# A change to a kernel

A Trainium2 kernel in raw Bass. Each change is traced through the code before it is run; then its result is given, and at the end why.

## The inputs

From the reference program:

~~~python
kernel_name = 'mk_seq_preln_d1_jaxref_r4_5b5533'
_drawn_inputs = setup_inputs
def setup_inputs(seed: int=0):
    np.random.seed(seed)
    _w = jnp.asarray
    def _L0_attn_setup():
        import jax, jax.numpy as jnp
        import numpy as np
        H = 16
        def _pairwise_l2(pos):
            sq = jnp.sum((pos[:, :, None, :] - pos[:, None, :, :]) ** 2, axis=-1)
            safe = jnp.where(sq > 0, sq, 1.0)
            return jnp.where(sq > 0, jnp.sqrt(safe), 0.0)
        key = jax.random.key(seed)
        ks = jax.random.split(key, 12)
        B, S, D = (2, 512, 256)
        init = lambda k, shape: jax.random.normal(k, shape, dtype=jnp.float32) * 0.02
        return {'x': jax.random.normal(ks[0], (B, S, D), dtype=jnp.float32), 'wq': init(ks[1], (D, D)), 'bq': init(ks[2], (D,)), 'wk': init(ks[3], (D, D)), 'bk': init(ks[4], (D,)), 'wv': init(ks[5], (D, D)), 'bv': init(ks[6], (D,)), 'wo': init(ks[7], (D, D)), 'bo': init(ks[8], (D,)), 'w3d': init(ks[9], (3, D)), 'b3d': init(ks[10], (3,))}
    _L0_attn_in = _L0_attn_setup()
    def _L0_ffn_setup():
        import jax, jax.numpy as jnp
        import numpy as np
        import math
        D_IN = 256
        FEATURES = (1024, 1024, 256)
        BATCH, SEQ = (8, 512)
        def _conn_dense(kernel_bool, x):
            w = jnp.where(kernel_bool, jnp.float32(1.0), jnp.float32(-1.0))
            return x @ w
        key = jax.random.key(seed)
        kx, kk0, kk1, kk2 = jax.random.split(key, 4)
        x = jax.random.normal(kx, (BATCH, SEQ, D_IN), dtype=jnp.float32)
        k0 = jax.random.randint(kk0, (2 * D_IN, FEATURES[0]), 0, 2).astype(jnp.bool_)
        k1 = jax.random.randint(kk1, (FEATURES[0], FEATURES[1]), 0, 2).astype(jnp.bool_)
        k2 = jax.random.randint(kk2, (FEATURES[1], FEATURES[2]), 0, 2).astype(jnp.bool_)
        s0 = jnp.asarray(1.0 / math.sqrt(2 * D_IN), dtype=jnp.float32)
        s1 = jnp.asarray(1.0 / math.sqrt(FEATURES[0]), dtype=jnp.float32)
        s2 = jnp.asarray(1.0 / math.sqrt(FEATURES[1]), dtype=jnp.float32)
        return {'x': x, 'k0': k0, 'k1': k1, 'k2': k2, 's0': s0, 's1': s1, 's2': s2}
    _L0_ffn_in = _L0_ffn_setup()
    _d = {'L0_attn_x': _L0_attn_in['x'], 'L0_attn_wq': _L0_attn_in['wq'], 'L0_attn_bq': _L0_attn_in['bq'], 'L0_attn_wk': _L0_attn_in['wk'], 'L0_attn_bk': _L0_attn_in['bk'], 'L0_attn_wv': _L0_attn_in['wv'], 'L0_attn_bv': _L0_attn_in['bv'], 'L0_attn_wo': _L0_attn_in['wo'], 'L0_attn_bo': _L0_attn_in['bo'], 'L0_attn_w3d': _L0_attn_in['w3d'], 'L0_attn_b3d': _L0_attn_in['b3d'], 'L0_ffn_k0': _L0_ffn_in['k0'], 'L0_ffn_k1': _L0_ffn_in['k1'], 'L0_ffn_k2': _L0_ffn_in['k2'], 'L0_ffn_s0': _L0_ffn_in['s0'], 'L0_ffn_s1': _L0_ffn_in['s1'], 'L0_ffn_s2': _L0_ffn_in['s2']}
    _x0 = _d['L0_attn_x']
    _d['L0_attn_x'] = jax.random.normal(jax.random.fold_in(jax.random.key(seed), 1), (8, 512, 256), dtype=_x0.dtype)
    del _x0
    return _d
def setup_inputs(seed=0):
    import zlib
    import numpy as np
    out = dict(_drawn_inputs(seed))
    spreads = {}
    factors = {'L0_attn_wv': 4.824,
     'L0_attn_bv': 8.0,
     'L0_attn_wo': 4.188,
     'L0_attn_bo': 3.003,
     'L0_attn_w3d': 8.0,
     'L0_attn_b3d': 8.0}
    for name, (base, spread) in spreads.items():
        noise = np.random.default_rng([zlib.crc32(name.encode()), seed]).standard_normal(out[name].shape)
        drawn = base * np.exp(spread * noise) if base else spread * noise
        out[name] = jnp.asarray(drawn.astype(out[name].dtype))
    for name, factor in factors.items():
        out[name] = (out[name] * factor).astype(out[name].dtype)
    return out
~~~

## The kernel

This version passes the check below. Parts that the changes do not touch are left out, as marked.

~~~python
from contextlib import ExitStack
import concourse.bass as bass
from concourse import mybir
ALU = mybir.AluOpType
ACT = mybir.ActivationFunctionType
F32 = mybir.dt.float32
F16 = mybir.dt.float16
BF16 = mybir.dt.bfloat16
U8 = mybir.dt.uint8
I32 = mybir.dt.int32
AX_X = mybir.AxisListType.X
P = 128
HEADS = 16
EPS = 1e-5
TINY = 2.0 ** -100
XN_SCALE = 2.0 ** 10
W0_SCALE = 2.0 ** -4
W1_SCALE = 2.0 ** -10
OUT_SCALE = 2.0 ** 4 * 4.0
W_SCALE = 2.0 ** 14
V_SCALE = 2.0 ** 6
E_SCALE = 2.0 ** 15
FBANKS = 3
def block_kernel(nc, x, wv, bv, wo, bo, w3d, b3d, k0, k1, k2, s0, s1, s2, out):
    BATCHES, SEQ, D = x.shape
    FF = k1.shape[0]
    NT = SEQ // P
    ND = D // P
    NF = FF // P
    COORDS = w3d.shape[0]
    PARTS = 3
    SCORE_SCALE = 1.0 / (D // HEADS) ** 0.5
    USES = 2 * NF + NT // 2
    VC = D + COORDS
    ROW = [sum(SEQ - j * P for j in range(kt)) for kt in range(NT)]
    NS = ROW[-1] + SEQ - (NT - 1) * P
    NS_OPS = NT * COORDS
    W1_ON_POOL = NF - 2
    KEY_ORDER = [*range(1, NT), 0]
    CHUNKS = [(SEQ, NS), (0, SEQ)]
    assert USES % FBANKS == 0 and FF == k0.shape[1] and k0.shape[0] == 2 * D
    with ExitStack() as ctx:
        def sb(name, shape, dt):
            return ctx.enter_context(nc.sbuf_tensor(name, shape, dt))
        def psum(name, shape, dt=F32):
            return ctx.enter_context(nc.psum_tensor(name, shape, dt))
        def sem(name):
            return ctx.enter_context(nc.semaphore(name))
# ... lines 49 to 63 left out
        bv_wide = sb("bv_wide", [P, ND, P], F32)
        wo_t = sb("wo_t", [P, ND, D], F32)
        wvo = sb("wvo", [P, 2, ND, VC], F16)
        bo_wide = sb("bo_wide", [P, D], F32)
        v_bias = sb("v_bias", [P, D], F32)
# ... lines 69 to 71 left out
        magnitudes = sb("magnitudes", [P, 2], F32)
        w_factors = sb("w_factors", [P, 3], F32)
        out_factor = sb("out_factor", [P, 2], F32)
        k0_bits = sb("k0_bits", [P, 2 * ND, FF], U8)
        k1_bits = sb("k1_bits", [P, NF, FF], U8)
        k2_bits = sb("k2_bits", [P, NF, D], U8)
        w0_diff = sb("w0_diff", [P, ND, FF], F16)
        w0 = sb("w0", [P, ND, FF], F16)
        w1 = sb("w1", [P, NF, FF], F16)
        w2 = sb("w2", [P, NF, D], F16)
        x_in = sb("x_in", [P, NT, D], F32)
        x_keep = sb("x_keep", [P, NT, D], F32)
        stats1 = sb("stats1", [P, NT, 6], F32)
# ... lines 85 to 118 left out
        fbank = [psum(f"fbank{i}", [P, 512]) for i in range(FBANKS)]
        coord_bank = [psum(f"coord_bank{c}", [P, SEQ]) for c in range(COORDS)]
        mbank = [psum(f"mbank{i}", [P, 512]) for i in range(2)]
        early_turn_banks = fbank[1:3]
# ... lines 123 to 128 left out
        k0_loaded = sem("k0_loaded")
        k1_loaded = sem("k1_loaded")
        k2_loaded = sem("k2_loaded")
# ... lines 132 to 139 left out
        wvo_summed = sem("wvo_summed")
# ... lines 141 to 146 left out
        powers_known = sem("powers_known")
        weights_hi_made = sem("weights_hi_made")
        w3d_made = sem("w3d_made")
        wvo_made = sem("wvo_made")
        v_bias_made = sem("v_bias_made")
        signs_made = sem("signs_made")
        factors_made = sem("factors_made")
        out_factor_made = sem("out_factor_made")
        w0_diffed = sem("w0_diffed")
        w0_made = sem("w0_made")
        w1_made = sem("w1_made")
        w2_made = sem("w2_made")
        x_loaded = sem("x_loaded")
        keep_loaded = sem("keep_loaded")
        stats1_done = sem("stats1_done")
# ... lines 162 to 177 left out
        coords_spread = sem("coords_spread")
        squares_done = sem("squares_done")
        early_diff_done = sem("early_diff_done")
        early_squares_done = sem("early_squares_done")
# ... lines 182 to 197 left out
        xn2_done = sem("xn2_done")
# ... lines 199 to 201 left out
        bank_summed = sem("bank_summed")
        relu_hi_done = sem("relu_hi_done")
        bank_free = sem("bank_free")
        y_stored = sem("y_stored")
        block = ctx.enter_context(nc.Block())
        def squares_before(i):
            return i * NS_OPS - NT
        def tokens(dram, i):
            return dram[i].rearrange("(t p) d -> p t d", p=P)
        def spread(vector):
            return vector.rearrange("(a n) -> a n", a=1).to_broadcast([P, vector.shape[0]])
        @block.sync
        def _(sp):
            def load_x(i):
                if not (isinstance(i, int) and i == 0):
                    sp.wait_ge(xn1_done, i * NT)
                sp.dma_start(x_in[:, :, :], tokens(x, i)).then_inc(x_loaded, 16)
            def load_keep(i):
                if not (isinstance(i, int) and i == 0):
                    sp.wait_ge(biased, i * NT)
                sp.dma_start(x_keep[:, :, :], tokens(x, i)).then_inc(keep_loaded, 16)
            def move_x1(i):
                sp.dma_start(x1_cur[:, :, :], x1_new[:, :, :]).then_inc(x1_moved, 16)
            def store_y(n):
                for half in range(2):
                    sp.wait_ge(bank_free, n * USES + 2 * NF + half + 1 + FBANKS)
                    t = 2 * half
                    sp.dma_start(tokens(out, n)[:, t:t + 2, :], y[:, t:t + 2, :]).then_inc(y_stored, 16)
# ... lines 230 to 244 left out
            def body(n, keep, ahead):
                if ahead:
                    load_x(n + 3)
                if keep:
                    load_keep(n + 2)
                store_y(n)
                sp.wait_ge(y_stored, n * 32 + 32)
                sp.wait_ge(x1_done, n * NT + 2 * NT)
                move_x1(n + 1)
# ... lines 254 to 260 left out
        def _(pool):
            def rstd1_of(i):
                pool.wait_ge(ve1_done, i * 1 + 1)
                nc.gpsimd.tensor_tensor(rstd1[:, :], ve1[:, :], neg_half[:, :], ALU.pow).then_inc(rstd1_done, 1)
            def rstd2_of(i):
                pool.wait_ge(ve2_done, i * 1 + 1)
                nc.gpsimd.tensor_tensor(rstd2[:, :], ve2[:, :], neg_half[:, :], ALU.pow).then_inc(rstd2_done, 1)
            def mask(i):
                for kt in KEY_ORDER:
                    pool.wait_ge(exp_done, i * 2 + (2 if kt == 0 else 1))
                    diagonal = probs[:, ROW[kt]:ROW[kt] + P]
                    nc.gpsimd.tensor_tensor(diagonal, diagonal, causal[:, :], ALU.mult).then_inc(masked, 1)
            def bias_x(i):
                pool.wait_ge(keep_loaded, i * 16 + 16)
                if not (isinstance(i, int) and i == 0):
                    pool.wait_ge(x1_done, i * NT)
                for t in range(NT):
                    nc.gpsimd.tensor_tensor(x_biased[:, t, :], x_keep[:, t, :], v_bias[:, :], ALU.add)\
                        .then_inc(biased, 1)
            nc.gpsimd.memset(ident[:, :], 0.0).then_inc(filled, 1)
            nc.gpsimd.memset(neg_half[:, :], -0.5).then_inc(filled, 1)
            nc.gpsimd.memset(causal[:, :], 1.0).then_inc(filled, 1)
            nc.gpsimd.memset(pick[:, :, :], 0.0).then_inc(filled, 1)
            pool.wait_ge(filled, 1)
            nc.gpsimd.affine_select(out=ident[:, :], in_=ident[:, :], compare_op=ALU.not_equal, fill=1.0, base=0,
                                    pattern=[[-1, P]], channel_multiplier=1).then_inc(ident_made, 1)
            pool.wait_ge(ident_made, 1)
            nc.gpsimd.tensor_copy(identb[:, :], ident[:, :]).then_inc(ident_made, 1)
            rstd1_of(0)
            pool.wait_ge(filled, 4)
            nc.gpsimd.affine_select(out=causal[:, :], in_=causal[:, :], compare_op=ALU.is_ge, fill=0.0, base=0,
                                    pattern=[[1, P]], channel_multiplier=-1).then_inc(consts_made, 1)
            for part in range(PARTS):
                pool.wait_ge(consts_made, 1 + part)
                nc.gpsimd.affine_select(out=pick[:, :, :], in_=pick[:, :, :], compare_op=ALU.not_equal, fill=1.0,
                                        base=-COORDS * part, pattern=[[-1, COORDS], [0, P]],
                                        channel_multiplier=1).then_inc(consts_made, 1)
            pool.wait_ge(k1_loaded, 16)
            pool.wait_ge(factors_made, 3)
            for c in range(W1_ON_POOL):
                nc.gpsimd.tensor_scalar(w1[:, c, :], k1_bits[:, c, :], w_factors[:, 1:2], w_factors[:, 2:3],
                                        ALU.mult, ALU.add).then_inc(w1_made, 1)
            rstd1_of(1)
            pool.wait_ge(v_bias_made, 1)
            bias_x(0)
            mask(0)
            rstd2_of(0)
            pool.wait_ge(k2_loaded, 16)
            nc.gpsimd.tensor_scalar(w2[:, :, :], k2_bits[:, :, :], 2.0, -1.0, ALU.mult, ALU.add).then_inc(w2_made, 1)
            def body(n, ahead):
                if ahead:
                    rstd1_of(n + 2)
                mask(n + 1)
                bias_x(n + 1)
                rstd2_of(n + 1)
# ... lines 316 to 319 left out
        def _(act):
            def xn1_hi(i, banks=mbank):
                for c in range(ND):
                    act.wait_ge(xn1_turned, i * ND + c + 1)
                    if c == 0 and not (isinstance(i, int) and i == 0):
                        act.wait_ge(v_summed, i * NT)
                    nc.scalar.activation(xn1_t[:, 0, c, :], banks[c][:, :], ACT.Copy).then_inc(xn1_t_hi_done, 1)
            def v_hi(i, t, banks=2 * mbank):
                act.wait_ge(v_summed, i * NT + t + 1)
                if t == 0 and not (isinstance(i, int) and i == 0):
                    act.wait_ge(attn_summed, i * NT)
                nc.scalar.activation(v[:, 0, t, 0:D], banks[t][:, 0:D], ACT.Copy,
                                     scale=V_SCALE / (XN_SCALE * W_SCALE)).then_inc(v_hi_done, 1)
            def pos_t_out(i):
                act.wait_ge(pos_turned, i * 1 + 1)
                if not (isinstance(i, int) and i == 0):
                    act.wait_ge(coords_spread, i * 1)
                pt = mbank[0][0:PARTS * COORDS, 0:SEQ // 2].bitcast(BF16)
                nc.scalar.activation(pos_t[:, :], pt, ACT.Copy).then_inc(pos_t_done, 1)
            def squares(i, kt, coords=range(COORDS)):
                if kt == NT - 1 and 0 in coords:
                    act.wait_ge(coords_spread, i * 1 + 1)
                    act.wait_ge(pos_neg_done, i * 1 + 1)
                    if not (isinstance(i, int) and i == 0):
                        act.wait_ge(sum_xyz_done, i * 2)
                n = SEQ - kt * P
                for c in coords:
                    nc.scalar.activation(square[:, c, ROW[kt]:ROW[kt] + n], coord_bank[c][:, kt * P:SEQ],
                                         ACT.Square, bias=pos_neg[:, kt, c:c + 1]).then_inc(squares_done, 1)
            def distance(i, h):
                act.wait_ge(sum_xyz_done, i * 2 + h + 1)
                a, b = CHUNKS[h]
                nc.scalar.activation(dist[:, a:b], sum_xyz[:, a:b], ACT.Sqrt).then_inc(dist_done, 1)
            def exponent(i, h):
                act.wait_ge(dist_done, i * 2 + h + 1)
                if h == 0 and not (isinstance(i, int) and i == 0):
                    act.wait_ge(probs_done, i * NT)
                a, b = CHUNKS[h]
                nc.scalar.activation(probs[:, a:b], dist[:, a:b], ACT.Exp, scale=-SCORE_SCALE).then_inc(exp_done, 1)
            def probs_high(i):
                for j, kt in enumerate(KEY_ORDER):
                    act.wait_ge(masked, i * NT + j + 1)
                    if j == 0 and not (isinstance(i, int) and i == 0):
                        act.wait_ge(attn_summed, i * NT)
                    row = slice(ROW[kt], ROW[kt] + SEQ - kt * P)
                    nc.scalar.activation(probs_hi[:, row], probs[:, row], ACT.Copy, scale=E_SCALE)\
                        .then_inc(probs_hi_done, 1)
            def h_hi(i):
                for c in range(ND):
                    act.wait_ge(xn2_turned, i * ND + c + 1)
                    nc.scalar.activation(h_t[:, 0, c, :], mbank[c][:, :], ACT.Copy).then_inc(h_hi_done, 1)
            def relu_hi(n, use):
                act.wait_ge(bank_summed, n * USES + use + 1)
                r = r0 if use < NF else r1
                nc.scalar.activation(r[:, 0, use % NF, :], fbank[use % FBANKS][:, :], ACT.Relu)\
                    .then_inc(relu_hi_done, 1)
            act.dma_start(small_rows[0:COORDS * ND, :], w3d.rearrange("c (a p) -> (c a) p", p=P))\
                .then_inc(small_loaded, 16)
            act.dma_start(small_rows[COORDS * ND:, :], bv.rearrange("(a p) -> a p", p=P)).then_inc(small_loaded, 16)
            act.dma_start(b3d_wide[:, :], spread(b3d)).then_inc(rows_loaded, 16)
            for c in range(ND):
                act.wait_ge(wo_turned, c + 1)
                nc.scalar.activation(wo_t[:, c, :], mbank[c][:, 0:D], ACT.Copy).then_inc(wo_t_made, 1)
            xn1_hi(0)
            pos_t_out(0)
            for kt in (3, 2, 1):
                squares(0, kt, range(COORDS - 1))
            for c in range(ND):
                act.wait_ge(powers_known, 2)
                nc.scalar.activation(wvo[:, 0, c, 0:D], fbank[1 + c][:, 0:D], ACT.Copy, scale=factors[:, 0, 0:1])\
                    .then_inc(weights_hi_made, 1)
            squares(0, 0, range(COORDS - 1))
            distance(0, 0)
            distance(0, 1)
            v_hi(0, 0)
            v_hi(0, 1)
            exponent(0, 0)
            v_hi(0, 2)
            exponent(0, 1)
            v_hi(0, 3)
            probs_high(0)
            xn1_hi(1, early_turn_banks)
            act.wait_ge(k1_loaded, 16)
            act.wait_ge(factors_made, 3)
            for c in range(W1_ON_POOL, NF):
                nc.scalar.activation(w1[:, c, :], k1_bits[:, c, :], ACT.Identity, bias=w_factors[:, 2:3],
                                     scale=w_factors[:, 1:2]).then_inc(w1_made, 1)
            for t in range(NT):
                v_hi(1, t, early_v_banks)
            h_hi(0)
            def body(n, attention, ahead):
                relu_hi(n, 0)
                relu_hi(n, 1)
                if attention:
                    pos_t_out(n + 1)
                relu_hi(n, 2)
                relu_hi(n, 3)
                relu_hi(n, 4)
                for m, c in ((5, 0), (6, 1), (7, 2)):
                    if attention:
                        squares(n + 1, NT - 1, [c])
                    relu_hi(n, m)
                if attention:
                    squares(n + 1, 2)
                    squares(n + 1, 1)
                    squares(n + 1, 0)
                relu_hi(n, NF)
                if attention:
                    distance(n + 1, 0)
                    distance(n + 1, 1)
                relu_hi(n, NF + 1)
                if attention:
                    exponent(n + 1, 0)
                    exponent(n + 1, 1)
                relu_hi(n, NF + 2)
                if attention:
                    probs_high(n + 1)
                for m in range(3, 7):
                    relu_hi(n, NF + m)
                if ahead:
                    xn1_hi(n + 2)
                relu_hi(n, NF + 7)
                if attention:
                    h_hi(n + 1)
                if ahead:
                    for t in range(NT):
                        v_hi(n + 2, t)
# ... lines 447 to 451 left out
        def _(dve):
# ... lines 453 to 466 left out
            def ln1(i):
                dve.wait_ge(x_loaded, i * 16 + 16)
                for t in range(NT):
                    nc.vector.bn_stats(stats1[:, t, :], x_in[:, t, :]).then_inc(stats1_done, 1)
                moments(i, stats1, stats1_done, mean1, ve1, part1, part1_done, XN_SCALE ** -2, ve1_done)
            def normalize1(i):
                dve.wait_ge(rstd1_done, i * 1 + 1)
                dve.wait_ge(part1_done, i * 5 + 5)
                if not (isinstance(i, int) and i == 0):
                    dve.wait_ge(xn1_turned, i * ND)
                for t in range(NT):
                    nc.vector.tensor_scalar(xn1[:, t, :], x_in[:, t, :], mean1[:, t:t + 1], rstd1[:, t:t + 1],
                                            ALU.subtract, ALU.mult).then_inc(xn1_done, 1)
            def xn1_lo(i, banks=mbank):
                for c in range(ND):
                    dve.wait_ge(xn1_t_hi_done, i * ND + c + 1)
                    nc.vector.tensor_tensor(xn1_t[:, 1, c, :], banks[c][:, :], xn1_t[:, 0, c, :], ALU.subtract)\
                        .then_inc(xn1_t_done, 1)
            def v_lo(i, t, banks=2 * mbank):
                dve.wait_ge(v_hi_done, i * NT + t + 1)
                nc.vector.scalar_tensor_tensor(out=v[:, 1, t, 0:D], in0=banks[t][:, 0:D],
                                               scalar=V_SCALE / (XN_SCALE * W_SCALE), in1=v[:, 0, t, 0:D],
                                               op0=ALU.mult, op1=ALU.subtract).then_inc(v_done, 1)
            def positions(i, t, sums, spread_bias, tiles):
                if t == 0 and not (isinstance(i, int) and i == 0):
                    dve.wait_ge(squares_done, squares_before(i))
                nc.vector.scalar_tensor_tensor(out=pos[:, t:t + tiles, :], in0=sums, scalar=factors[:, 1, 1:2],
                                               in1=spread_bias, op0=ALU.mult, op1=ALU.add).then_inc(pos_done, tiles)
            def positions_of(i, t, banks=2 * mbank):
                dve.wait_ge(v_summed, i * NT + t + 1)
                positions(i, t, banks[t][:, D:VC], b3d_wide[:, :], 1)
            def split_pos(i):
                dve.wait_ge(pos_done, i * NT + NT)
                nc.vector.tensor_scalar(pos_neg[:, :, :], pos[:, :, :], -1.0, None, ALU.mult).then_inc(pos_neg_done, 1)
                nc.vector.tensor_copy(pos_parts[:, :, 0, :], pos[:, :, :]).then_inc(split_done, 1)
                dve.wait_ge(split_done, i * 5 + 1)
# ... lines 503 to 506 left out
                dve.wait_ge(split_done, i * 5 + 3)
                nc.vector.tensor_tensor(pos_rest[:, 1], pos_rest[:, 0], pos_parts[:, :, 1, :], ALU.subtract)\
                    .then_inc(split_done, 1)
                dve.wait_ge(split_done, i * 5 + 4)
                nc.vector.tensor_copy(pos_parts[:, :, 2, :], pos_rest[:, 1]).then_inc(split_done, 1)
            def early_squares(kt):
                if kt == NT - 1:
                    dve.wait_ge(coords_spread, 1)
                row = slice(ROW[kt], ROW[kt] + SEQ - kt * P)
                c = COORDS - 1
                nc.vector.tensor_scalar(early_diff[:, row], coord_bank[c][:, kt * P:SEQ], pos_neg[:, kt, c:c + 1],
                                        None, ALU.add).then_inc(early_diff_done, 1)
                dve.wait_ge(early_diff_done, NT - kt)
                nc.vector.tensor_tensor(square[:, c, row], early_diff[:, row], early_diff[:, row], ALU.mult)\
                    .then_inc(early_squares_done, 1)
            def sums(i, h):
                a, b = CHUNKS[h]
                if isinstance(i, int) and i == 0:
                    dve.wait_ge(squares_done, (COORDS - 1) * (NT - (1 if h == 0 else 0)))
                    dve.wait_ge(early_squares_done, NT - (1 if h == 0 else 0))
                else:
                    dve.wait_ge(squares_done, squares_before(i) + NS_OPS - (COORDS if h == 0 else 0))
                nc.vector.scalar_tensor_tensor(out=sum_xy[:, a:b], in0=square[:, 0, a:b], scalar=TINY,
                                               in1=square[:, 1, a:b], op0=ALU.max, op1=ALU.add)\
                    .then_inc(sum_xy_done, 1)
                dve.wait_ge(sum_xy_done, i * 2 + h + 1)
                nc.vector.tensor_tensor(sum_xyz[:, a:b], sum_xy[:, a:b], square[:, 2, a:b], ALU.add)\
                    .then_inc(sum_xyz_done, 1)
            def probs_low(i):
                for j, kt in enumerate(KEY_ORDER):
                    dve.wait_ge(probs_hi_done, i * NT + j + 1)
                    row = slice(ROW[kt], ROW[kt] + SEQ - kt * P)
                    nc.vector.scalar_tensor_tensor(out=probs_lo[:, row], in0=probs[:, row], scalar=E_SCALE,
                                                   in1=probs_hi[:, row], op0=ALU.mult, op1=ALU.subtract)\
                        .then_inc(probs_done, 1)
            def residual(i, t):
                dve.wait_ge(attn_summed, i * NT + t + 1)
                nc.vector.reciprocal(rsum[:, 0, t:t + 1], mbank[t % 2][:, D:D + 1]).then_inc(rsum_done, 1)
                dve.wait_ge(rsum_done, i * 2 * NT + 2 * t + 1)
                nc.vector.tensor_scalar(rsum[:, 1, t:t + 1], rsum[:, 0, t:t + 1], factors[:, 0, 1:2], None, ALU.mult)\
                    .then_inc(rsum_done, 1)
                dve.wait_ge(biased, i * NT + t + 1)
                if t == 0 and not (isinstance(i, int) and i == 0):
                    dve.wait_ge(x1_moved, i * 16)
                dve.wait_ge(rsum_done, i * 2 * NT + 2 * t + 2)
                nc.vector.scalar_tensor_tensor(out=x1_new[:, t, :], in0=mbank[t % 2][:, 0:D],
                                               scalar=rsum[:, 1, t:t + 1], in1=x_biased[:, t, :],
                                               op0=ALU.mult, op1=ALU.add).then_inc(x1_done, 1)
            def ln2_stats(i, t):
                dve.wait_ge(x1_done, i * NT + t + 1)
                nc.vector.bn_stats(stats2[:, t, :], x1_new[:, t, :]).then_inc(stats2_done, 1)
            def ln2_var(i):
                moments(i, stats2, stats2_done, mean2, ve2, part2, part2_done, XN_SCALE ** -2, ve2_done)
# ... lines 560 to 567 left out
            def h_lo(i):
                for c in range(ND):
                    dve.wait_ge(h_hi_done, i * ND + c + 1)
                    nc.vector.tensor_tensor(h_t[:, 1, c, :], mbank[c][:, :], h_t[:, 0, c, :], ALU.subtract)\
                        .then_inc(h_done, 1)
# ... lines 573 to 588 left out
            def powers_of(j):
                dve.wait_ge(largest_turned, 2 - j)
                row = largest_row[:, j:j + 1]
                up, down = powers[:, j, 0:1], powers[:, j, 1:2]
                at = (1 - j) * 5
                nc.vector.reduce_max(row, fbank[0][0:1, 0:P], AX_X).then_inc(power_steps, 1)
                dve.wait_ge(power_steps, at + 1)
                nc.vector.tensor_scalar(row, row, TINY, None, ALU.max).then_inc(power_steps, 1)
                dve.wait_ge(power_steps, at + 2)
                nc.vector.tensor_scalar(down.bitcast(I32), row.bitcast(I32), 0xFF << 23, None, ALU.bitwise_and)\
                    .then_inc(power_steps, 1)
                dve.wait_ge(power_steps, at + 3)
                nc.vector.tensor_scalar(up.bitcast(I32), down.bitcast(I32), -1.0, float(254 << 23),
                                        ALU.mult, ALU.add).then_inc(power_steps, 1)
                dve.wait_ge(power_steps, at + 4)
                nc.vector.tensor_scalar(up, up, W_SCALE, None, ALU.mult)
                nc.vector.tensor_scalar(down, down, 1.0 / V_SCALE if j == 0 else 1.0 / (XN_SCALE * W_SCALE), None,
                                        ALU.mult).then_inc(power_steps, 1)
                dve.wait_ge(powers_spread, 2 - j)
                nc.vector.tensor_copy(factors[:, j, :], fbank[0][:, P:P + 2]).then_inc(powers_known, 1)
# ... lines 609 to 633 left out
            dve.wait_ge(signs_made, 1)
            nc.vector.tensor_scalar(signs[:, :], signs[:, :], -1.0, None, ALU.add).then_inc(signs_made, 1)
            dve.wait_ge(signs_made, 2)
            nc.vector.tensor_tensor(magnitudes[:, :], scales[:, 0:2], signs[:, :], ALU.mult).then_inc(signs_made, 1)
            nc.vector.tensor_scalar(w_factors[:, 0:1], signs[:, 0:1], 2.0 * W0_SCALE, None, ALU.mult)\
                .then_inc(factors_made, 1)
            nc.vector.tensor_scalar(w_factors[:, 1:2], signs[:, 1:2], 2.0 * W1_SCALE, None, ALU.mult)\
                .then_inc(factors_made, 1)
            nc.vector.tensor_scalar(w_factors[:, 2:3], signs[:, 1:2], -W1_SCALE, None, ALU.mult)\
                .then_inc(factors_made, 1)
            xn1_lo(0)
            dve.wait_ge(rows_loaded, 32)
# ... lines 646 to 649 left out
            for c in range(ND):
                dve.wait_ge(wvo_summed, c + 1)
                nc.vector.tensor_reduce(largest_of_tile[:, c:c + 1], fbank[1 + c][:, 0:D], AX_X, ALU.max,
                                        apply_absolute_value=True).then_inc(abs_done, 1)
            dve.wait_ge(abs_done, ND)
            nc.vector.reduce_max(largest[:, 0:1], largest_of_tile[:, :], AX_X).then_inc(largest_found, 1)
            dve.wait_ge(k0_loaded, 16)
            dve.wait_ge(factors_made, 3)
            nc.vector.tensor_tensor(w0_diff[:, :, :], k0_bits[:, 0:ND, :], k0_bits[:, ND:2 * ND, :], ALU.subtract)\
                .then_inc(w0_diffed, 1)
            dve.wait_ge(w0_diffed, 1)
            nc.vector.tensor_scalar(w0[:, :, :], w0_diff[:, :, :], w_factors[:, 0:1], None, ALU.mult)\
                .then_inc(w0_made, 1)
            early_squares(3)
            early_squares(2)
            powers_of(0)
            early_squares(1)
            sums(0, 0)
            early_squares(0)
            sums(0, 1)
            for c in range(ND):
                dve.wait_ge(weights_hi_made, c + 1)
                nc.vector.scalar_tensor_tensor(out=wvo[:, 1, c, 0:D], in0=fbank[1 + c][:, 0:D],
                                               scalar=factors[:, 0, 0:1], in1=wvo[:, 0, c, 0:D],
                                               op0=ALU.mult, op1=ALU.subtract).then_inc(wvo_made, 1)
            dve.wait_ge(wvo_summed, ND + 1)
            nc.vector.tensor_tensor(v_bias[:, :], fbank[0][:, D:2 * D], bo_wide[:, :], ALU.add)\
                .then_inc(v_bias_made, 1)
            ln1(1)
            v_lo(0, 0)
            v_lo(0, 1)
            normalize1(1)
            v_lo(0, 2)
            v_lo(0, 3)
            probs_low(0)
            xn1_lo(1, early_turn_banks)
            dve.wait_ge(signs_made, 3)
            nc.vector.scalar_tensor_tensor(out=out_factor[:, 0:1], in0=magnitudes[:, 0:1], scalar=OUT_SCALE,
                                           in1=magnitudes[:, 1:2], op0=ALU.mult, op1=ALU.mult)\
                .then_inc(out_factor_made, 1)
            dve.wait_ge(out_factor_made, 1)
            nc.vector.tensor_tensor(out_factor[:, 1:2], out_factor[:, 0:1], scales[:, 2:3], ALU.mult)\
                .then_inc(out_factor_made, 1)
            dve.wait_ge(out_factor_made, 2)
            for t in range(NT):
                residual(0, t)
                ln2_stats(0, t)
            ln2_var(0)
            for t in range(2):
                v_lo(1, t, early_v_banks)
                positions_of(1, t, early_v_banks)
            normalize2(0)
            for t in range(2, NT):
                v_lo(1, t, early_v_banks)
# ... lines 704 to 706 left out
            def body(n, attention, ahead):
                for m in range(NF):
                    relu_lo(n, m)
                if attention:
                    sums(n + 1, 0)
                relu_lo(n, NF)
                if attention:
                    sums(n + 1, 1)
                if ahead:
                    ln1(n + 2)
                relu_lo(n, NF + 1)
                if ahead:
                    normalize1(n + 2)
                relu_lo(n, NF + 2)
                if attention:
                    probs_low(n + 1)
                relu_lo(n, NF + 3)
                relu_lo(n, NF + 4)
                if attention:
                    for t in range(2):
                        residual(n + 1, t)
                        ln2_stats(n + 1, t)
                relu_lo(n, NF + 5)
                if attention:
                    for t in range(2, NT):
                        residual(n + 1, t)
                        ln2_stats(n + 1, t)
                    ln2_var(n + 1)
                relu_lo(n, NF + 6)
                if attention:
                    normalize2(n + 1)
                if ahead:
                    xn1_lo(n + 2)
                relu_lo(n, NF + 7)
                if attention:
                    h_lo(n + 1)
                finish(n, 0)
                if ahead:
                    for t in range(NT):
                        v_lo(n + 2, t)
                        positions_of(n + 2, t)
                    split_pos(n + 2)
                finish(n, 1)
# ... lines 750 to 754 left out
        def _(pe):
            def turn_xn1(i, banks=mbank):
                pe.wait_ge(xn1_done, i * NT + NT)
                for c in range(ND):
                    for t in range(NT):
                        last = nc.tensor.transpose(banks[c][:, t * P:(t + 1) * P], xn1[:, t, c * P:(c + 1) * P],
                                                   ident[:, :])
                    last.then_inc(xn1_turned, 1)
            PASSES = ((0, 0), (0, 1), (1, 0))
            def values(i, t, columns=VC, banks=2 * mbank):
                if t == 0:
                    pe.wait_ge(xn1_t_done, i * ND + ND)
                if banks[t] in banks[:t]:
                    pe.wait_ge(v_done, i * NT + t - 1)
                    if columns > D:
                        pe.wait_ge(pos_done, i * NT + t - 1)
                for c in range(ND):
                    for a, b in PASSES:
                        last = nc.tensor.matmul(banks[t][:, 0:columns], xn1_t[:, a, c, t * P:(t + 1) * P],
                                                wvo[:, b, c, 0:columns], start=(c == 0 and (a, b) == (0, 0)),
                                                stop=(c == ND - 1 and (a, b) == PASSES[-1]))
                last.then_inc(v_summed, 1)
            def turn_pos(i):
                pe.wait_ge(split_done, i * 5 + 5)
                pt = mbank[0][0:PARTS * COORDS, 0:SEQ // 2].bitcast(BF16)
                for t in range(NT):
                    last = nc.tensor.transpose(pt[:, t * P:(t + 1) * P],
                                               pos_parts[:, t].rearrange("p a c -> p (a c)"), identb[:, :])
                last.then_inc(pos_turned, 1)
            def spread_coords(i):
                pe.wait_ge(pos_t_done, i * 1 + 1)
                if not (isinstance(i, int) and i == 0):
                    pe.wait_ge(squares_done, squares_before(i))
                for c in range(COORDS):
                    last = nc.tensor.matmul(coord_bank[c][:, :], pick[:, c, :], pos_t[:, :], start=True, stop=True)
                last.then_inc(coords_spread, 1)
            def attend(i, qt):
                if qt == 0:
                    pe.wait_ge(probs_done, i * NT + NT)
                    pe.wait_ge(v_done, i * NT + NT)
                if qt >= 2:
                    pe.wait_ge(x1_done, i * NT + qt - 1)
                for kt in range(qt + 1):
                    col = ROW[kt] + (qt - kt) * P
                    for a, b in PASSES:
                        e = (probs_hi, probs_lo)[a]
                        last = nc.tensor.matmul(mbank[qt % 2][:, 0:D + 1], e[:, col:col + P], v[:, b, kt, :],
                                                start=(kt == 0 and (a, b) == (0, 0)),
                                                stop=(kt == qt and (a, b) == PASSES[-1]))
                last.then_inc(attn_summed, 1)
            def turn_xn2(i):
                pe.wait_ge(xn2_done, i * NT + NT)
                for c in range(ND):
                    for t in range(NT):
                        last = nc.tensor.transpose(mbank[c][:, t * P:(t + 1) * P], xn2[:, t, c * P:(c + 1) * P],
                                                   ident[:, :])
                    last.then_inc(xn2_turned, 1)
            def hidden(n, use, weights, source, k_tiles):
                m = use % NF
                if m or weights is w0:
                    pe.wait_ge(bank_free, n * USES + use + 1)
                for k in range(k_tiles):
# ... lines 817 to 820 left out
                    for part in range(2):
                        last = nc.tensor.matmul(fbank[use % FBANKS][:, :], weights[:, k, m * P:(m + 1) * P],
                                                source[:, part, k, :], start=(k == 0 and part == 0),
                                                stop=(k == k_tiles - 1 and part == 1))
                last.then_inc(bank_summed, 1)
            def layer0(n, m):
                hidden(n, m, w0, h_t, ND)
            def layer1(n, m):
                hidden(n, NF + m, w1, r0, NF)
            def layer2(n, half, tiles=(0, 1)):
                use = 2 * NF + half
                if half == 1 and 0 in tiles:
# ... lines 833 to 844 left out
            def turn_largest(j):
                pe.wait_ge(largest_found, 2 - j)
                nc.tensor.transpose(fbank[0][0:1, 0:P], largest[:, j:j + 1], ident[:, :]).then_inc(largest_turned, 1)
            def spread_powers(j):
                pe.wait_ge(power_steps, (2 - j) * 5)
                nc.tensor.matmul(fbank[0][:, P:P + 2], ones_row[:, :], powers[:, j, :], start=True, stop=True)\
                    .then_inc(powers_spread, 1)
            def wvo_tile(c):
                for j in range(ND):
                    last = nc.tensor.matmul(fbank[1 + c][:, 0:D], wv_rows[:, j, c * P:(c + 1) * P], wo_t[:, j, :],
                                            start=(j == 0), stop=(j == ND - 1))
                last.then_inc(wvo_summed, 1)
# ... lines 857 to 861 left out
            for c in range(ND):
                for o in range(ND):
                    last = nc.tensor.transpose(mbank[c][:, o * P:(o + 1) * P], wo_rows[:, o, c * P:(c + 1) * P],
                                               ident[:, :])
                last.then_inc(wo_turned, 1)
            turn_largest(1)
            pe.wait_ge(wo_t_made, ND)
# ... lines 869 to 875 left out
            for t in range(NT):
                at = 2 * P + t * COORDS
                for c in range(ND):
                    for a, b in PASSES:
                        last = nc.tensor.matmul(fbank[0][:, at:at + COORDS], xn1_t[:, a, c, t * P:(t + 1) * P],
                                                wvo[:, b, c, D:VC], start=(c == 0 and (a, b) == (0, 0)),
                                                stop=(c == ND - 1 and (a, b) == PASSES[-1]))
            last.then_inc(pos_summed, 1)
            wvo_tile(1)
            pe.wait_ge(ident_made, 2)
            turn_pos(0)
            pe.wait_ge(consts_made, 1 + PARTS)
            spread_coords(0)
            turn_largest(0)
            spread_powers(0)
            pe.wait_ge(bv_spread, ND)
            pe.wait_ge(powers_known, 2)
            for j in range(ND):
                last = nc.tensor.matmul(fbank[0][:, D:2 * D], bv_wide[:, j, :], wo_t[:, j, :],
                                        start=(j == 0), stop=(j == ND - 1))
            last.then_inc(wvo_summed, 1)
            pe.wait_ge(wvo_made, ND)
            pe.wait_ge(pos_t_done, 1)
            for t in range(NT):
                values(0, t, D)
            turn_xn1(1, early_turn_banks)
            for qt in range(NT):
                attend(0, qt)
            pe.wait_ge(v_bias_made, 1)
            pe.wait_ge(squares_done, squares_before(1))
            pe.wait_ge(early_squares_done, NT)
            for t in range(NT):
                values(1, t, banks=early_v_banks)
            pe.wait_ge(x1_done, NT)
            turn_xn2(0)
            pe.wait_ge(v_done, 2 * NT)
            pe.wait_ge(pos_done, 2 * NT)
            pe.wait_ge(w0_made, 1)
            pe.wait_ge(w1_made, NF)
            pe.wait_ge(w2_made, 1)
            def body(n, attention, ahead):
                layer0(n, 0)
                layer0(n, 1)
                if attention:
                    turn_pos(n + 1)
                layer0(n, 2)
                layer0(n, 3)
                if attention:
                    spread_coords(n + 1)
                for m in range(4, NF):
                    layer0(n, m)
                for m in range(0, 5):
                    layer1(n, m)
                if attention:
                    attend(n + 1, 0)
                    attend(n + 1, 1)
                layer1(n, 5)
                if attention:
                    attend(n + 1, 2)
                    attend(n + 1, 3)
                layer1(n, 6)
                if ahead:
                    pe.wait_ge(x1_done, n * NT + 2 * NT)
                    turn_xn1(n + 2)
                layer1(n, 7)
                if attention:
                    if ahead:
                        pe.wait_ge(xn1_t_done, n * ND + 3 * ND)
                    turn_xn2(n + 1)
                layer2(n, 0)
                if ahead:
                    pe.wait_ge(h_done, n * ND + 2 * ND)
                    values(n + 2, 0)
                    values(n + 2, 1)
                layer2(n, 1, [0])
                if ahead:
                    values(n + 2, 2)
                    values(n + 2, 3)
                layer2(n, 1, [1])
# ... lines 955 to 958 left out
INPUTS = ["L0_attn_x", "L0_attn_wv", "L0_attn_bv", "L0_attn_wo", "L0_attn_bo", "L0_attn_w3d", "L0_attn_b3d",
          "L0_ffn_k0", "L0_ffn_k1", "L0_ffn_k2", "L0_ffn_s0", "L0_ffn_s1", "L0_ffn_s2"]
def kernel(**inputs):
# ... lines 962 to 966 left out
    for name in INPUTS:
# ... lines 968 to 971 left out
        args.append(nc.dram_tensor(name + "_dram", a.shape, mybir.dt.from_np(a.dtype), kind="ExternalInput").ap())
    shape = inputs["L0_attn_x"].shape
    args.append(nc.dram_tensor("out_dram", shape, F32, kind="ExternalOutput").ap())
# ... lines 975 to 978 left out
~~~

## The check

Each version is built for the chip and then run in the instruction-level simulator with its race detector on. The run must end, and the outputs must be finite and agree with the reference within bounds. A version can fail by a data race, a semaphore race, a deadlock, NaN or inf, wrong values, a read of memory that it has not written, or a refusal by the build. The simulator fills memory that was never written with NaN and refuses most reads of bytes that still belong to an earlier tile. The race detector takes semaphore waits and drains, with what follows from them, as order. Queue order serves between TensorE's matmuls and transposes, except in the row-tile case below; on another engine it does not order a compute instruction's write after an earlier compute instruction's read, whatever the distance. It also counts as data races, when nothing orders them, two engines on one PSUM bank and 32-partition quadrant, reads included; two matmuls from different row tiles of one tiling mode into one bank and quadrant; and two Pool instructions in which different Q7 cores both read or both write the same 16 partitions, the cores being counted from each operand's start partition. A wait on an engine's compute instruction covers its earlier compute instructions. Most reads of SBUF or PSUM bytes last written under another tensor's name are refused, padding included.

## Change 1, to the kernel above

~~~diff
--- before.py
+++ after.py
@@ -35,6 +35,7 @@
     ROW = [sum(SEQ - j * P for j in range(kt)) for kt in range(NT)]
     NS = ROW[-1] + SEQ - (NT - 1) * P
     NS_OPS = NT * COORDS
+    EARLY = (3, 2)
     W1_ON_POOL = NF - 2
     KEY_ORDER = [*range(1, NT), 0]
     CHUNKS = [(SEQ, NS), (0, SEQ)]
@@ -75,7 +76,7 @@
         k0_bits = sb("k0_bits", [P, 2 * ND, FF], U8)
         k1_bits = sb("k1_bits", [P, NF, FF], U8)
         k2_bits = sb("k2_bits", [P, NF, D], U8)
-        w0_diff = sb("w0_diff", [P, ND, FF], F16)
+        w0_minus = sb("w0_minus", [P, ND, FF], F16)
         w0 = sb("w0", [P, ND, FF], F16)
         w1 = sb("w1", [P, NF, FF], F16)
         w2 = sb("w2", [P, NF, D], F16)
@@ -152,7 +153,7 @@
         signs_made = sem("signs_made")
         factors_made = sem("factors_made")
         out_factor_made = sem("out_factor_made")
-        w0_diffed = sem("w0_diffed")
+        w0_scaled = sem("w0_scaled")
         w0_made = sem("w0_made")
         w1_made = sem("w1_made")
         w2_made = sem("w2_made")
@@ -205,7 +206,7 @@
         y_stored = sem("y_stored")
         block = ctx.enter_context(nc.Block())
         def squares_before(i):
-            return i * NS_OPS - NT
+            return i * NS_OPS - len(EARLY)
         def tokens(dram, i):
             return dram[i].rearrange("(t p) d -> p t d", p=P)
         def spread(vector):
@@ -300,13 +301,23 @@
             for c in range(W1_ON_POOL):
                 nc.gpsimd.tensor_scalar(w1[:, c, :], k1_bits[:, c, :], w_factors[:, 1:2], w_factors[:, 2:3],
                                         ALU.mult, ALU.add).then_inc(w1_made, 1)
+            pool.wait_ge(k0_loaded, 16)
+            for c in range(ND):
+                for half, to in enumerate((w0, w0_minus)):
+                    nc.gpsimd.tensor_scalar(to[:, c, :], k0_bits[:, half * ND + c, :], w_factors[:, 0:1], 0.0,
+                                            ALU.mult, ALU.add).then_inc(w0_scaled, 1)
+                pool.wait_ge(w0_scaled, 2 * c + 2)
+                nc.gpsimd.tensor_tensor(w0[:, c, :], w0[:, c, :], w0_minus[:, c, :], ALU.subtract)\
+                    .then_inc(w0_made, 1)
             rstd1_of(1)
+            mask(0)
             pool.wait_ge(v_bias_made, 1)
             bias_x(0)
-            mask(0)
+            pool.wait_ge(k2_loaded, 16)
+            for c in range(0, NF, NF // 2):
+                nc.gpsimd.tensor_scalar(w2[:, c:c + NF // 2, :], k2_bits[:, c:c + NF // 2, :], 2.0, -1.0,
+                                        ALU.mult, ALU.add).then_inc(w2_made, 1)
             rstd2_of(0)
-            pool.wait_ge(k2_loaded, 16)
-            nc.gpsimd.tensor_scalar(w2[:, :, :], k2_bits[:, :, :], 2.0, -1.0, ALU.mult, ALU.add).then_inc(w2_made, 1)
             def body(n, ahead):
                 if ahead:
                     rstd1_of(n + 2)
@@ -382,16 +393,17 @@
                 nc.scalar.activation(wo_t[:, c, :], mbank[c][:, 0:D], ACT.Copy).then_inc(wo_t_made, 1)
             xn1_hi(0)
             pos_t_out(0)
-            for kt in (3, 2, 1):
+            for kt in EARLY:
                 squares(0, kt, range(COORDS - 1))
             for c in range(ND):
                 act.wait_ge(powers_known, 2)
                 nc.scalar.activation(wvo[:, 0, c, 0:D], fbank[1 + c][:, 0:D], ACT.Copy, scale=factors[:, 0, 0:1])\
                     .then_inc(weights_hi_made, 1)
-            squares(0, 0, range(COORDS - 1))
+            squares(0, 1)
+            squares(0, 0)
             distance(0, 0)
+            v_hi(0, 0)
             distance(0, 1)
-            v_hi(0, 0)
             v_hi(0, 1)
             exponent(0, 0)
             v_hi(0, 2)
@@ -510,22 +522,20 @@
                 dve.wait_ge(split_done, i * 5 + 4)
                 nc.vector.tensor_copy(pos_parts[:, :, 2, :], pos_rest[:, 1]).then_inc(split_done, 1)
             def early_squares(kt):
-                if kt == NT - 1:
+                if kt == EARLY[0]:
                     dve.wait_ge(coords_spread, 1)
                 row = slice(ROW[kt], ROW[kt] + SEQ - kt * P)
                 c = COORDS - 1
                 nc.vector.tensor_scalar(early_diff[:, row], coord_bank[c][:, kt * P:SEQ], pos_neg[:, kt, c:c + 1],
                                         None, ALU.add).then_inc(early_diff_done, 1)
-                dve.wait_ge(early_diff_done, NT - kt)
+                dve.wait_ge(early_diff_done, EARLY.index(kt) + 1)
                 nc.vector.tensor_tensor(square[:, c, row], early_diff[:, row], early_diff[:, row], ALU.mult)\
                     .then_inc(early_squares_done, 1)
             def sums(i, h):
                 a, b = CHUNKS[h]
                 if isinstance(i, int) and i == 0:
-                    dve.wait_ge(squares_done, (COORDS - 1) * (NT - (1 if h == 0 else 0)))
-                    dve.wait_ge(early_squares_done, NT - (1 if h == 0 else 0))
-                else:
-                    dve.wait_ge(squares_done, squares_before(i) + NS_OPS - (COORDS if h == 0 else 0))
+                    dve.wait_ge(early_squares_done, len(EARLY))
+                dve.wait_ge(squares_done, squares_before(i + 1) - (COORDS if h == 0 else 0))
                 nc.vector.scalar_tensor_tensor(out=sum_xy[:, a:b], in0=square[:, 0, a:b], scalar=TINY,
                                                in1=square[:, 1, a:b], op0=ALU.max, op1=ALU.add)\
                     .then_inc(sum_xy_done, 1)
@@ -653,36 +663,19 @@
                                         apply_absolute_value=True).then_inc(abs_done, 1)
             dve.wait_ge(abs_done, ND)
             nc.vector.reduce_max(largest[:, 0:1], largest_of_tile[:, :], AX_X).then_inc(largest_found, 1)
-            dve.wait_ge(k0_loaded, 16)
-            dve.wait_ge(factors_made, 3)
-            nc.vector.tensor_tensor(w0_diff[:, :, :], k0_bits[:, 0:ND, :], k0_bits[:, ND:2 * ND, :], ALU.subtract)\
-                .then_inc(w0_diffed, 1)
-            dve.wait_ge(w0_diffed, 1)
-            nc.vector.tensor_scalar(w0[:, :, :], w0_diff[:, :, :], w_factors[:, 0:1], None, ALU.mult)\
-                .then_inc(w0_made, 1)
-            early_squares(3)
-            early_squares(2)
             powers_of(0)
-            early_squares(1)
+            dve.wait_ge(wvo_summed, ND + 1)
+            nc.vector.tensor_tensor(v_bias[:, :], mbank[1][:, 0:D], bo_wide[:, :], ALU.add)\
+                .then_inc(v_bias_made, 1)
+            for kt in EARLY:
+                early_squares(kt)
             sums(0, 0)
-            early_squares(0)
-            sums(0, 1)
             for c in range(ND):
                 dve.wait_ge(weights_hi_made, c + 1)
                 nc.vector.scalar_tensor_tensor(out=wvo[:, 1, c, 0:D], in0=fbank[1 + c][:, 0:D],
                                                scalar=factors[:, 0, 0:1], in1=wvo[:, 0, c, 0:D],
                                                op0=ALU.mult, op1=ALU.subtract).then_inc(wvo_made, 1)
-            dve.wait_ge(wvo_summed, ND + 1)
-            nc.vector.tensor_tensor(v_bias[:, :], fbank[0][:, D:2 * D], bo_wide[:, :], ALU.add)\
-                .then_inc(v_bias_made, 1)
-            ln1(1)
-            v_lo(0, 0)
-            v_lo(0, 1)
-            normalize1(1)
-            v_lo(0, 2)
-            v_lo(0, 3)
-            probs_low(0)
-            xn1_lo(1, early_turn_banks)
+            sums(0, 1)
             dve.wait_ge(signs_made, 3)
             nc.vector.scalar_tensor_tensor(out=out_factor[:, 0:1], in0=magnitudes[:, 0:1], scalar=OUT_SCALE,
                                            in1=magnitudes[:, 1:2], op0=ALU.mult, op1=ALU.mult)\
@@ -691,9 +684,18 @@
             nc.vector.tensor_tensor(out_factor[:, 1:2], out_factor[:, 0:1], scales[:, 2:3], ALU.mult)\
                 .then_inc(out_factor_made, 1)
             dve.wait_ge(out_factor_made, 2)
+            ln1(1)
+            v_lo(0, 0)
+            v_lo(0, 1)
+            normalize1(1)
+            v_lo(0, 2)
+            v_lo(0, 3)
+            probs_low(0)
             for t in range(NT):
                 residual(0, t)
                 ln2_stats(0, t)
+                if t == 1:
+                    xn1_lo(1, early_turn_banks)
             ln2_var(0)
             for t in range(2):
                 v_lo(1, t, early_v_banks)
@@ -803,9 +805,10 @@
                                                 stop=(kt == qt and (a, b) == PASSES[-1]))
                 last.then_inc(attn_summed, 1)
             def turn_xn2(i):
-                pe.wait_ge(xn2_done, i * NT + NT)
                 for c in range(ND):
                     for t in range(NT):
+                        if c == 0:
+                            pe.wait_ge(xn2_done, i * NT + t + 1)
                         last = nc.tensor.transpose(mbank[c][:, t * P:(t + 1) * P], xn2[:, t, c * P:(c + 1) * P],
                                                    ident[:, :])
                     last.then_inc(xn2_turned, 1)
@@ -884,35 +887,34 @@
             wvo_tile(1)
             pe.wait_ge(ident_made, 2)
             turn_pos(0)
+            turn_largest(0)
             pe.wait_ge(consts_made, 1 + PARTS)
             spread_coords(0)
-            turn_largest(0)
             spread_powers(0)
             pe.wait_ge(bv_spread, ND)
-            pe.wait_ge(powers_known, 2)
             for j in range(ND):
-                last = nc.tensor.matmul(fbank[0][:, D:2 * D], bv_wide[:, j, :], wo_t[:, j, :],
+                last = nc.tensor.matmul(mbank[1][:, 0:D], bv_wide[:, j, :], wo_t[:, j, :],
                                         start=(j == 0), stop=(j == ND - 1))
             last.then_inc(wvo_summed, 1)
             pe.wait_ge(wvo_made, ND)
             pe.wait_ge(pos_t_done, 1)
+            pe.wait_ge(v_bias_made, 1)
             for t in range(NT):
                 values(0, t, D)
             turn_xn1(1, early_turn_banks)
             for qt in range(NT):
                 attend(0, qt)
-            pe.wait_ge(v_bias_made, 1)
             pe.wait_ge(squares_done, squares_before(1))
-            pe.wait_ge(early_squares_done, NT)
+            pe.wait_ge(early_squares_done, len(EARLY))
             for t in range(NT):
                 values(1, t, banks=early_v_banks)
             pe.wait_ge(x1_done, NT)
             turn_xn2(0)
             pe.wait_ge(v_done, 2 * NT)
             pe.wait_ge(pos_done, 2 * NT)
-            pe.wait_ge(w0_made, 1)
+            pe.wait_ge(w0_made, ND)
             pe.wait_ge(w1_made, NF)
-            pe.wait_ge(w2_made, 1)
+            pe.wait_ge(w2_made, 2)
             def body(n, attention, ahead):
                 layer0(n, 0)
                 layer0(n, 1)
~~~

### Trace

1. Hunks in order.
- `EARLY = (3, 2)` is added. `w0_diff` becomes `w0_minus` with the same shape, and `w0_diffed` becomes `w0_scaled`.
- `squares_before` subtracts `len(EARLY)` = 2 instead of 4.
- Pool: builds `w0` from `k0_bits`; `mask(0)` goes before `bias_x(0)`; `w2` is made in two halves before `rstd2_of(0)`.
- ACT: c = 2 is left out only for kt 3 and 2; `squares(0, 1)` and `squares(0, 0)` now take all three coordinates; `v_hi(0, 0)` moves between the two distances.
- DVE: `early_squares` and `sums` get new counts; `w0` work leaves; `powers_of(0)` and `v_bias` go before `early_squares`; `wvo` low halves, `out_factor`, `ln1(1)` and `xn1_lo(1)` move.
- PE: `turn_xn2` waits tile by tile; `turn_largest(0)` goes before `spread_coords(0)`; the bias product goes to `mbank[1]` without the `powers_known` wait; `v_bias_made` is awaited earlier; final counts change.

2. Square counts. With NT = 4 and COORDS = 3, NS_OPS = 12. For i = 0 ACT increments 2+2 for kt 3 and 2, then 3+3, which makes 10. `squares_before(1)` = 12 - 2 = 10. After i = 1 the total is 22 = `squares_before(2)`, and so on. `sums(0, 0)` waits for 10 - 3 = 7 = 4 + 3, that is, through kt = 1. `sums(0, 1)` waits for 10. Both also wait for `early_squares_done` 2. `early_diff_done` goes 1, 2, matching `EARLY.index(kt) + 1`. The counts are right.

3. Pool weights. `w_factors` is covered by the earlier `pool.wait_ge(factors_made, 3)`, and `k0_bits` by the new `k0_loaded` wait. For c = 0 the two products make `w0_scaled` 2, and the wait is 2; for c = 1 they make 4, and the wait is 4. The subtract then reads `w0` and `w0_minus` after both writes. `w0_made` reaches ND = 2, the number PE waits for. All operands are SBUF, which Pool may use. `w2_made` reaches 2 over c = 0 and c = 4, also as awaited.

4. Pool order. `rstd1_of(1)` needs `ve1_done` 2 from `ln1(1)`, which DVE issues after `sums(0, 1)`; neither depends on `mask(0)`. `mask(0)` needs `exp_done`, from ACT after the distances. `bias_x(0)` needs `v_bias_made`, and `residual(0, 0)` awaits `biased` later. No cycle appears.

5. Does the bias product overwrite a live `mbank[1]`? Its last earlier readers are `xn1_hi(0)` and `xn1_lo(0)` with c = 1. PE's `turn_pos(0)` waits for `split_done` 5, which DVE reaches after `xn1_lo(0)`, itself behind `xn1_t_hi_done`. The body of `split_pos` is partly left out, but its last increment is printed. The DVE add waits for `wvo_summed` ND + 1 = 3. `values(0, 1, D)` refills `mbank[1]` only after `pe.wait_ge(v_bias_made, 1)`. This bank is ordered.

6. The removed `powers_known` wait kept PE out of `fbank[0]` during the factor copy. The bias no longer goes there, and the later `v_bias_made` wait covers that DVE copy, which precedes the add. `turn_largest(0)` writes `fbank[0]` after `largest_found` 2, behind the DVE's earlier reads of positions. That closes.

7. Start-up cycle check. DVE `powers_of(0)` waits for `powers_spread` 2. PE reaches `spread_powers(0)` after `spread_coords(0)`, which needs `pos_t_done` from ACT and `consts_made` 4 from Pool. Neither needs DVE beyond `split_pos`. ACT's wait for `powers_known` 2 is then met. `v_hi(0, 0)` needs PE `values(0, 0, D)`, which needs `wvo_made` 2; DVE makes those after `sums(0, 0)`, whose 7 squares ACT has already issued. No deadlock.

8. Who reads `coord_bank[2]` in the start-up? DVE does, in `early_squares(3)` and `early_squares(2)`: `nc.vector.tensor_scalar(early_diff[:, row], coord_bank[c][:, kt * P:SEQ], ...)` with c = 2. ACT now does too: `squares(0, 1)` with the default `range(COORDS)` reaches c = 2 and reads `coord_bank[2][:, 128:512]`, then `squares(0, 0)` reads `[:, 0:512]`. Previously all of c = 2 for i = 0 was on DVE, and ACT's squares for i = 0 touched banks 0 and 1 only.

9. Are those reads ordered? The waits in `squares` stand under `if kt == NT - 1 and 0 in coords:`, so kt = 1 and kt = 0 bring none. The last ACT wait before them is `act.wait_ge(powers_known, 2)`. On DVE the second `powers_known` increment is the end of `powers_of(0)`; the `v_bias` add and both `early_squares` come after it. So that wait covers none of the early reads. In the other direction, before `early_squares` DVE waits for `largest_turned`, `powers_spread`, `wvo_summed`, `coords_spread` and its own steps, among others, none of which follows ACT's squares. The waits on `early_squares_done` are in DVE's `sums` and in PE before `values(1, ...)`; ACT has none until `distance(0, 0)`, which comes after the squares.

10. Trip by hand. After `powers_known` = 2, ACT runs two `wvo` copies of 256 elements, then c = 0 and c = 1 of kt = 1, then c = 2. DVE meanwhile waits for the bias product, adds it, then runs kt = 3 (128 elements), its square, kt = 2 (256 elements). Both cover all 128 partitions of one bank, with only speed between them. The Trainium skill's PSUM page states that a ScalarE read with a VectorE read of one bank and quadrant collides, disjoint columns included. The check counts reads as well. The two sets of reads are unordered.

11. Other places. In `square`, c = 2 rows of kt 3 and 2 come from DVE and rows 1 and 0 from ACT, in disjoint columns, and `sums` awaits both. `xn1_lo(1)` after `residual(0, 1)` delays only `values(1)`, which waits for `xn1_t_done`; `attend(0, 2)` needs only `x1_done` 1, so nothing blocks. `turn_xn2` still has all four tiles awaited before c = 1; `normalize2` is left out, but the DVE reads of `mbank` by `residual` precede it.

12. Forecast: the values, counts and slots hold, and no wait is starved. The fault met first is the unordered pair on `coord_bank[2]`, between ACT `squares(0, 1)` with c = 2 and DVE `early_squares`. The lack of order is in the program on any schedule. A PSUM bank conflict, reported as a data race, is expected.

Verdict before the run: it fails with a data race (chance of passing: 8 in 100).

### Result

The version failed with a data race.

~~~text
PsumBankConflict: PSUM bank conflict (core 0): DVE READ(coord_bank2) and the earlier Activation READ(coord_bank2) both use PSUM bank 5, partitions 0-31, and nothing orders them: the earlier instruction is Activation instruction #20 and engine DVE is only synchronized with Activation instructions through #8.
Prior Instruction I-303 : ACT Activation out=[dt.float32@square_set+2560:[[3840, 128], [1, 512]]] in=[dt.float32@coord_bank2_set:[[512, 128], [1, 512]], dt.float32@pos_neg_set+2:[[12, 128], [1, 1]], 1, 0] func=ActivationFunctionType.Square  update:S[squares_done]++1
Current Instruction I-714 : DVE TensorScalarPtr wait:S[coords_spread]>=1 out=[dt.float32@early_diff_set+1152:[[1280, 128], [1, 128]]] in=[dt.float32@coord_bank2_set+384:[[512, 128], [1, 128]], dt.float32@pos_neg_set+11:[[12, 128], [1, 1]]] op0=AluOpType.add reverse0=False op1=AluOpType.bypass reverse1=False apply_transpose=False is_tensor_scalar_addr=False is_scalar_tensor_tensor=False is_tensor_tensor_scan=False negate_second_output=False  update:S[early_diff_done]++1
~~~

## Trying a fix

Steps 8 and 9 found this fault: Activation I-303, with output offset 2560 = 2 * 1280, is the c = 2 square of `squares(0, 0)`; DVE I-714, at bank offset 384, is `early_squares(3)`. ACT needs a wait for both `early_diff_done` increments before `squares(0, 1)`.

~~~diff
--- before.py
+++ after.py
@@ -400,4 +400,5 @@
                 nc.scalar.activation(wvo[:, 0, c, 0:D], fbank[1 + c][:, 0:D], ACT.Copy, scale=factors[:, 0, 0:1])\
                     .then_inc(weights_hi_made, 1)
+            act.wait_ge(early_diff_done, len(EARLY))
             squares(0, 1)
             squares(0, 0)
~~~

`early_diff_done` reaches 2 when both DVE reads of `coord_bank[2]` are complete, so both later ACT reads of it are ordered. No cycle appears: DVE reaches these reads after `powers_of(0)` and PE's bias product, neither of which needs squares of kt 1 or 0, and `sums(0, 0)` comes later. The semaphore has no later increments. The main risk left is a second conflict that the first hid, perhaps through a bank choice in a left-out line. Chance of passing: 88 in 100.

The patched version passed the check.

The run confirms the count and shows no second fault in the simulator; the patched version was not run on a chip. The patch cures the race, but adds more order than needed: c = 0 and c = 1 of `squares(0, 1)` read other banks and also wait. The wait could stand just before c = 2 of that call. The rest of the change stays, though no run tested its hunks alone.

## Why change 1 failed

The deciding rule is the check's: two engines on one PSUM bank and quadrant need an order between them, reads included. Before the change ACT took only c = 0 and 1 at start-up and DVE took all of c = 2, so no wait was needed. The Trainium skill's PSUM page measures a ScalarE read against a VectorE read as a collision with mostly wrong data, so on a chip overlapping reads would be expected to go wrong (not run).

The trace in hindsight. The forecast was right. Steps 8 and 9 decided it, and they hold.

Step 12 is imprecise: "between ACT `squares(0, 1)` with c = 2 and DVE `early_squares`". That pair is unordered too, but the message prints the pair with `squares(0, 0)`.

Step 11 says that the moved `xn1_lo(1)` "delays only `values(1)`". It also stands ahead of `residual(0, 2)` and the later DVE work in the queue; the `xn1_hi(1)` that it waits for needs none of that work, so nothing blocks.

Step 6 relies on start-up position reads whose calls are in left-out lines. The patched version retains the Pool, `mbank[1]` and `turn_xn2` edits and passes, so those doubts are settled for the simulator.

To carry over. When work on a PSUM bank is divided anew between two engines, check that waits, direct or through other engines, order each engine's accesses to one bank and quadrant against the other's, since disjoint columns and read-only access still collide.
